# A change to a kernel

A Trainium2 kernel in raw Bass. Each change is traced through the code before it is run; then its result is given, and at the end why.

## The kernel

This version passes the check below. Parts that the changes do not touch are left out, as marked.

~~~python
from contextlib import ExitStack
import numpy as np
import concourse.bass as bass
from concourse import mybir
F32 = mybir.dt.float32
F32R = mybir.dt.float32r
ALU = mybir.AluOpType
ACT = mybir.ActivationFunctionType
AX = mybir.AxisListType
B, C, HH, WW = 32, 64, 16, 16
N = HH * WW
P = 128
Q = B // 2
NT = Q * 2 * 2
NH, HD = 8, C // 8
KS = 5
E, HID = 16, 128
H3 = 8
G = 4
QG = Q // G
# ... lines 21 to 36 left out
def stage_front(nc, sem, A, K, Xc, xn, wqkv, brow, rows2, wproj, rowk, sely, epsv, T, bp, mask, QKf, V, FM, S):
    with ExitStack() as st:
        def sb(name, shape, dt=F32):
            return st.enter_context(nc.sbuf_tensor(name, shape, dt))
        ps = st.enter_context(nc.psum_tensor("q_ps", [P, 8, BANK], F32))
# ... lines 42 to 70 left out
        small, big_w, x_in = sem("n_small"), sem("n_bigw"), [sem(f"n_x{g}") for g in range(G)]
# ... lines 72 to 75 left out
        own_v, own_p, zeroed = sem("n_ownv"), sem("n_ownp"), sem("n_zero")
        sely_in, turned, rowk_sb, band_ps = (sem("n_" + n) for n in ("sy", "tu", "rks", "bp"))
# ... lines 78 to 81 left out
        loaded, mask_in, own_q = sem("q_loaded"), sem("q_mask"), sem("q_own")
# ... lines 83 to 90 left out
        def rows(ap):
# ... lines 92 to 94 left out
        with nc.Block() as block:
            @block.sync
            def _(sp):
                sp.dma_start(sp_[:, 0, :], A["L1_conv_scale_param"].rearrange("a b c -> (a b) c").to_broadcast([P, C])
                             ).then_inc(scale_in, 16)
                for g in range(G):
                    sp.dma_start(Xc[:, g * QG:(g + 1) * QG, :], x_v[:, g * QG:(g + 1) * QG, :]).then_inc(x_in[g], 16)
                sp.wait_ge(zeroed, 1)
# ... lines 103 to 114 left out
                sp.dma_start(dwb[:], A["L1_conv_dwc_b"].rearrange("(a d) -> a d", a=1).to_broadcast([P, HD])
                             ).then_inc(loaded, 16)
# ... lines 117 to 119 left out
            def _(pe):
# ... lines 121 to 125 left out
                pe.wait_ge(turned, 1)
                pe.transpose(ps[:, 1, 0:P], w1[:].rearrange("p a c -> p (a c)"), K["ident"][:])
                pe.transpose(ps[:, 1, P:2 * P], w2[:].rearrange("p a c -> p (a c)"), K["ident"][:]).then_inc(wt_ready, 1)
# ... lines 129 to 187 left out
            def _(act):
# ... lines 189 to 193 left out
                act.dma_start(K["ident"][:], A["k_ident"]).then_inc(big_w, 16)
                for half in range(2):
                    act.dma_start(w1[0:C, half, :], A["L1_conv_Wq"]).then_inc(big_w, 16)
                    act.dma_start(w1[C:P, half, :], A["L1_conv_Wkv"][0:C, :]).then_inc(big_w, 16)
                    act.dma_start(w2[0:C, half, :], A["L1_conv_Wkv"][C:2 * C, :]).then_inc(big_w, 16)
                    act.dma_start(w3[C:P, half, :], A["L1_conv_Wproj"]).then_inc(big_w, 16)
# ... lines 200 to 250 left out
                for g in range(G):
# ... lines 252 to 260 left out
                    if g == G - 1:
                        act.wait_ge(loaded, 16)
# ... lines 263 to 281 left out
            def cube(eng, g):
                eng.wait_ge(squared, g + 1)
                eng.tensor_tensor(part(QKf, g), S[:, g % 2], part(QK, g), ALU.mult).then_inc(cubed, 1)
# ... lines 285 to 291 left out
            def _(pool):
                then = counter(pool, own_p)
                pool.memset(brow[:].bitcast(F32), 0.0).then_inc(zeroed, 1)
                pool.memset(wqkv[:], 0.0).then_inc(zeroed, 1)
                pool.memset(wproj[:], 0.0).then_inc(zeroed, 1)
                then(pool.memset(K["ones"][:].bitcast(F32), 1.0))
                pool.wait_ge(big_w, 16 * 12)
                pool.tensor_copy(w2[C:P].rearrange("p a (d h) -> p a d h", d=HD),
                                 w3[C:P].rearrange("p a (h d) -> p a d h", d=HD)).then_inc(turned, 1)
                pool.wait_ge(turned, 1)
# ... lines 302 to 329 left out
            def _(dve):
# ... lines 331 to 335 left out
                for g in range(G):
                    dve.wait_ge(x_in[g], 16)
# ... lines 338 to 371 left out
                dve.wait_ge(zeroed, 3)
# ... lines 373 to 383 left out
                dve.scalar_tensor_tensor(out=nmr[:], in0=gm[:, :, 0], scalar=-1.0, in1=rs[:],
                                         op0=ALU.mult, op1=ALU.mult).then_inc(norm_ready, 1)
# ... lines 386 to 390 left out
                for g in range(G + 3):
# ... lines 392 to 397 left out
                    if 0 <= g - 1 < G:
# ... lines 399 to 403 left out
                        dve.tensor_reduce(n2[:, r], rows(S[:, (g - 1) % 2]), AX.X, ALU.add).then_inc(norms, 1)
                        dve.wait_ge(sixth, g)
                        dve.tensor_reduce(n6[:, r], rows(S6[:, (g - 1) % 2]), AX.X, ALU.add).then_inc(norms, 1)
                    if 0 <= g - 2 < G:
# ... lines 408 to 410 left out
                        dve.tensor_tensor(n2[:, r], n2[:, r], n6[:, r], ALU.mult).then_inc(f_ready, 1)
                        scale(dve, g - 2, 0)
def stage_attend(nc, sem, A, K, Xc, QKf, V, FM, wproj, mask, X, WR, XD, zeros, zeroed, weights_in, pooling):
    with ExitStack() as st:
        def sb(name, shape, dt=F32):
            return st.enter_context(nc.sbuf_tensor(name, shape, dt))
        ps = st.enter_context(nc.psum_tensor("a_ps", [P, 8, BANK], F32))
# ... lines 418 to 425 left out
        HQ = Q // PARTS
# ... lines 427 to 433 left out
        with nc.Block() as block:
            @block.sync
            def _(sp):
# ... lines 437 to 439 left out
                for part in range(PARTS):
                    rows = XD[part].rearrange("(p a b) c -> p a (b c)", p=P, b=8)
                    sp.dma_start(rows, zeros[:].unsqueeze(1).to_broadcast(rows.shape)).then_inc(zeroed, 16)
            @block.tensor
            def _(pe):
# ... lines 445 to 469 left out
                def turn(q):
                    if q % HQ == 0:
                        pe.wait_ge(qt_ev, (q // HQ + 1) * HQ // 2)
                    if q >= 2:
                        pe.wait_ge(o_ready, q - 1)
                    pe.wait_ge(yf_ready, q + 1)
                    for par in range(2):
                        ins = pe.transpose(ps[:, 2 + q % 2, par * P:(par + 1) * P], yf[:, q % 2, par], K["ident"][:])
                    ins.then_inc(t_mm, 1)
# ... lines 479 to 518 left out
            def _(act):
# ... lines 520 to 523 left out
                def turned(q):
# ... lines 525 to 527 left out
                    act.copy(oT[:, q % 2].rearrange("p a n -> p (a n)"), ps[:, 2 + q % 2, 0:2 * P]).then_inc(o_ready, 1)
                def out(q):
                    act.wait_ge(pr_mm, q + 1)
                    act.copy(X[:, q], ps[:, 6 + q % 2, 0:2 * P].rearrange("p (a n) -> p a n", a=2)).then_inc(pr_ev, 1)
# ... lines 532 to 581 left out
            def _(dve):
                then = counter(dve, own_v)
                def state(q):
# ... lines 585 to 587 left out
                    dve.tensor_tensor(BD[:, q, :, C:C + NH], m[:, :, 0:NH],
                                      ps[:, 4 + q % 2, P:P + 1].unsqueeze(1).to_broadcast([P, 2, NH]),
                                      ALU.mult).then_inc(kv_ev, 1)
                def ratio(q):
# ... lines 592 to 597 left out
                    dve.tensor_tensor(y[:, q % 2].rearrange("p a (b d h) -> p (a b) d h", b=2, d=HD),
                                      nd[:, :, 0:C].rearrange("p a (d h) -> p a d h", d=HD),
                                      z[:, q % 2].unsqueeze(2).to_broadcast([P, 4, HD, NH]),
                                      ALU.mult).then_inc(y_ready, 1)
# ... lines 602 to 631 left out
class LayerNorm:
    def __init__(self, nc, sem, st, tag, X, out, done, room=None, sq=None):
        self.X, self.out, self.done = X, out, done
        self.xm = st.enter_context(nc.sbuf_tensor(tag + "xm", [P, Q, 2, 2 * C], F32))[:] if room is None else room
        self.sq = st.enter_context(nc.sbuf_tensor(tag + "sq", [P, 2, QG * 4 * C], F32))[:] if sq is None else sq
# ... lines 637 to 644 left out
    def rows(self, t, g):
# ... lines 646 to 673 left out
    def sum(self, dve, then, g):
        s = self.cols(self.mean, g)
        then(dve.tensor_reduce(s, self.rows(self.X, g), AX.X, ALU.add))
        dve.tensor_scalar(s, s, -1.0 / C, None, ALU.mult).then_inc(self.mean_done, 1)
    def variance(self, dve, then, g):
# ... lines 679 to 681 left out
        dve.tensor_scalar(s, s, 1.0 / C, 1e-5, ALU.mult, ALU.add).then_inc(self.var_done, 1)
    def normalize(self, dve, then, g):
        dve.wait_ge(self.sd_done, g + 1)
        then(dve.reciprocal(self.cols(self.r, g), self.cols(self.var, g)))
        for o, i, r in self.out(g):
            ins = dve.tensor_tensor(o, i, r, ALU.mult)
# ... lines 688 to 693 left out
    def part_vector(self, dve, then, part, more=lambda g: None):
# ... lines 695 to 699 left out
            more(g)
    def vector(self, dve, then):
        for g in range(G + 3):
            if g < G:
                self.sum(dve, then, g)
            if 0 <= g - 2 < G:
                self.variance(dve, then, g - 2)
# ... lines 707 to 715 stand in the diff
        return [(ln.rows(ln.xm if xn is None else xn, g), ln.rows(ln.xm, g), ln.r[:, g * k:(g + 1) * k].unsqueeze(2).to_broadcast([P, k, C]))]
    return out
class Pooling:
    def __init__(self, nc, sem, kept, K, X):
        def sb(name, shape, dt=F32):
            return kept.enter_context(nc.sbuf_tensor("p_" + name, shape, dt))
        start = len(sem.used)
        self.K, self.X = K, X
# ... lines 724 to 729 left out
        self.loaded, self.zeroed, self.normed, self.ht_mm, self.ht_ev, self.w_mm, self.w_ev = (
            sem("p_" + n) for n in ("loaded", "zero", "normed", "htm", "hte", "wm", "we"))
        self.fc_mm, self.tanh_done, self.e_mm, self.e_read, self.exp_in, self.exp_out, self.a_ready, self.spread = (
            sem("p_" + n) for n in ("fc", "tanh", "em", "er", "xi", "xo", "ar", "sp"))
        self.ln = LayerNorm(nc, sem, kept, "p_", X, plain_norm_out(lambda: self.ln, None), self.normed, room=0, sq=0)
        self.sems = sem.used[start:]
# ... lines 736 to 740 left out
    def load(self, sp, A):
        for k in range(2):
            sp.dma_start(self.wf[:, k, :], A["L2_attn_fc_w"]).then_inc(self.loaded, 16)
            sp.dma_start(self.fb[k * C:(k + 1) * C, :], A["L2_attn_fc_b"].rearrange("(c a) -> c a", a=1)
                         ).then_inc(self.loaded, 16)
        sp.wait_ge(self.zeroed, 1)
        for k in range(2):
            sp.dma_start(self.sw[k * C:(k + 1) * C, k:k + 1], A["L2_attn_score_w"].rearrange("(c a) -> c a", a=1)
                         ).then_inc(self.loaded, 16)
    def clear(self, pool):
        pool.memset(self.sw[:], 0.0).then_inc(self.zeroed, 1)
        pool.memset(self.wbd[:], 0.0).then_inc(self.zeroed, 1)
    def weights_tensor(self, pe, bank):
        pe.wait_ge(self.loaded, 96)
        pe.transpose(bank[:, 0:C], self.wf[:].rearrange("p a c -> p (a c)"), self.K["ident"][0:C, 0:C]).then_inc(self.w_mm, 1)
    def weights_vector(self, dve, bank):
        dve.wait_ge(self.w_mm, 1)
        dve.wait_ge(self.zeroed, 2)
        for b2 in range(2):
            rows = slice(b2 * C, b2 * C + C)
            dve.tensor_copy(self.wbd[rows, b2, :], bank[rows, 0:C]).then_inc(self.w_ev, 1)
        dve.memset(self.m[:, :, 0:1], -3e38)
        dve.memset(self.s[:, :, 0:1], 0.0)
    def turn(self, pe, k, banks):
        pe.wait_ge(self.normed, k // 2 + 1)
        if k >= 2:
            pe.wait_ge(self.ht_ev, k - 1)
        if k == 1:
            pe.wait_ge(self.w_ev, 2)
        q = k * 2 % (Q // PARTS)
        for u in range(4):
            ins = pe.transpose(banks[k % 2][:, u * P:(u + 1) * P], self.H[:, q + u // 2, u % 2, :], self.K["ident"][:])
        ins.then_inc(self.ht_mm, 1)
    def copy(self, act, k, banks):
        act.wait_ge(self.ht_mm, k + 1)
        act.copy(self.HT[:, k % 4 * 4:k % 4 * 4 + 4].rearrange("p a n -> p (a n)"), banks[k % 2]).then_inc(self.ht_ev, 1)
# ... lines 777 to 795 left out
    def spread_scalar(self, act, part):
        BP = B // PARTS
# ... lines 798 to 804 left out
    def soften(self, dve, then, part, bank):
        BP = B // PARTS
        b0, b1 = part * BP, (part + 1) * BP
# ... lines 808 to 810 left out
        dve.tensor_copy(e[:, :, b].rearrange("p a (q b) -> p a q b", b=2),
                        bank[:, 0:NT // PARTS].rearrange("p (q a b) -> p a q b", a=2, b=2)).then_inc(self.e_read, 1)
# ... lines 813 to 827 left out
        if part == 0:
            dve.tensor_tensor(co[:, :, 0, b], co[:, :, 0, b], s[:, :, past], ALU.mult).then_inc(self.a_ready, 1)
        else:
            then(dve.tensor_tensor(co[:, :, 0, b], co[:, :, 0, b], s[:, :, past], ALU.mult))
            then(dve.tensor_copy(self.first[:], co[:, :, 0, b0]))
            dve.memset(co[:, :, 0, b0:b0 + 1], 0.0).then_inc(self.a_ready, 1)
        dve.wait_ge(self.a_ready, part + 1)
    def accumulate(self, dve, then, part):
        BP, HQ = B // PARTS, Q // PARTS
        b0, b1 = part * BP, (part + 1) * BP
# ... lines 838 to 849 left out
        for par in range(2):
            rows = self.X[:, part * HQ:(part + 1) * HQ, par, :].rearrange("p q (b c) -> p q b c", b=2)
# ... lines 852 to 862 left out
    def scalar(self, act, ps, part):
        self.ln.part_scalar(act, part)
        for k in range(4 * part, 4 * part + 4):
            self.copy(act, k, (ps[:, 0], ps[:, 1]))
# ... lines 867 to 880 left out
        self.accumulate(dve, then, part)
PARTS = 2
BS = 256
TH = NT // PARTS
UNIT = 2
SB = 4
BSB = BS // SB
# ... lines 888 to 894 stand in the diff
        def sb(name, shape, dt=F32):
            return kept.enter_context(nc.sbuf_tensor(L + name, shape, dt))
        self.nc, self.A, self.K, self.X, self.L, self.WR, self.XD, self.YD = nc, A, K, X, L, WR, XD, YD
        self.mx = sb("mx", [P, PARTS, 6, TH])
        self.slot = sb("slot", [P, PARTS, 2, TH], I32)
        self.owner = sb("owner", [P, PARTS, NBLK], I32)
        self.gw, self.gb = sb("gw", [P, 2, E]), sb("gb", [P, E])
# ... lines 902 to 904 left out
        def sems(*names):
            return [sem(L + n) for n in names]
        self.g_zeroed, self.g_loaded, self.normed = sems("gz", "gl", "nm")
        self.tr_mm, self.tr_ev, self.lg_mm, self.lg_out, self.exp_in, self.exp_out = sems("tm", "te", "lm", "lv", "xi", "xo")
        self.counted, self.summed, self.ranked, self.owned, self.slotted = sems("cn", "sm", "rk", "ow", "sl")
        self.scattered = sems(*(f"sc{h}" for h in range(PARTS)))
        self.gathered = sems(*(f"ga{j}" for j in range(PARTS * 4)))
        self.ln = LayerNorm(nc, sem, kept, L, X, plain_norm_out(lambda: self.ln, None), self.normed, room=0, sq=0)
    def tiles_room(self, st, tag, parts):
        self.ln.xm = st.enter_context(self.nc.sbuf_tensor(self.L + tag + "xm", [P, len(parts) * Q // PARTS, 2, 2 * C], F32))[:]
        for part in parts:
            tiles = self.ln.xm.rearrange("p q a (b c) -> p (q a b) c", b=2)
            self.XN[part] = tiles[:, part % len(parts) * TH:(part % len(parts) + 1) * TH]
    def routing_room(self, st, tag, ps, sq=None, **lent):
        def sb(name, shape, dt=F32):
            if name in lent:
                return lent[name]
            return st.enter_context(self.nc.sbuf_tensor(self.L + tag + name, shape, dt))
        self.ps = ps
        self.ln.sq = sb("sq", [P, 2, QG * 4 * C])[:] if sq is None else sq
        self.XT = sb("xt", [P, 4, 4 * P])
        self.lg, self.key, self.one1 = sb("lg", [P, TH, E]), sb("key", [P, TH, E]), sb("one1", [P, TH, E])
        self.tot, self.cum, self.off = sb("tot", [P, E, TH], F32R), sb("cum", [P, E, TH], F32R), sb("off", [P, TH, E])
        self.nbk = sb("nbk", [P, E, TH * P // BS])
        self.blk = sb("blk", [P, 4, E])
        self.own = sb("own", [P, NBLK, E])
        self.ownf = sb("ownf", [P, NBLK])
        self.slotf = sb("slotf", [P, TH])
    def blocks_room(self, st, sem):
        def sb(name, shape, dt=F32):
            return st.enter_context(self.nc.sbuf_tensor(self.L + name, shape, dt))
# ... lines 936 to 951 stand in the diff
        sp.wait_ge(self.g_zeroed, 1)
        for k in range(2):
            sp.dma_start(self.gw[k * C:(k + 1) * C, k, :], self.A[self.L + "_gate_w"]).then_inc(self.g_loaded, 16)
        sp.dma_start(self.gb[:], self.A[self.L + "_gate_b"].rearrange("(a c) -> a c", a=1).to_broadcast([P, E])
                     ).then_inc(self.g_loaded, 16)
    def sync(self, sp):
        def load(n):
            part = n // NU
            if n % NU == 0:
# ... lines 961 to 974 stand in the diff
                    load(part * NU + n)
# ... lines 976 to 982 stand in the diff
            for t in range(TH):
                pool.indirect_dma_start(self.XD[part], bass.IndirectOffsetOnAxis(self.slot[:, part, k, t:t + 1], 0),
                                        self.XN[part][:, t], None
                                        ).then_inc(self.scattered[part], 16)
# ... lines 987 to 993 stand in the diff
                                        bass.IndirectOffsetOnAxis(self.slot[:, part, k, t:t + 1], 0)
                                        ).then_inc(self.gathered[part * 4 + t // (TH // 4)], 16)
    def route_tensor(self, pe, part, between=lambda: None):
        ps, K = self.ps, self.K
        for g in range(2):
            for k in range(4 * part + 2 * g, 4 * part + 2 * g + 2):
# ... lines 1000 to 1002 left out
                for u in range(4):
                    i = 8 * (k % 4) + 2 * u
                    ins = pe.transpose(ps[:, k % 2, u * P:(u + 1) * P],
                                       self.XN[part][:, i:i + 2].rearrange("p t c -> p (t c)"), K["ident"][:])
# ... lines 1007 to 1010 left out
            for i in range(TH // 4):
                pe.wait_ge(self.tr_ev, 4 * part + 2 * g + i // 4 + 1)
                ins = pe.matmul(ps[:, 2 + 2 * g, i * 2 * E:(i + 1) * 2 * E],
# ... lines 1014 to 1023 left out
        pe.matmul(ps[:, 7, 0:E], K["ones"][:], self.cum[:, :, TH - 1], start=True, stop=True).then_inc(self.ranked, 1)
        pe.wait_ge(self.slotted, 2 * part + 2)
    def blocks(self, n):
        return min(UNIT, MAXBLK - n % NU * UNIT)
    def experts(self, eng, engine, n, b0, b1):
        if n % NU == 0:
            eng.wait_ge(self.owned, n // NU + 1)
        owners = self.owner[0:1, n // NU, n % NU * UNIT + b0:n % NU * UNIT + b1]
        _, found = self.nc.values_load_multi_w_load_instructions(owners, engines=[engine], min_val=0, max_val=E - 1)
        return found
    def stage(self, eng, engine, copy, n, b0, b1, done):
        found = self.experts(eng, engine, n, b0, b1)
# ... lines 1036 to 1062 stand in the diff
                pe.wait_ge(self.y_out, n - 1)
            pe.wait_ge(self.prod, n + 1)
            for b in range(self.blocks(n)):
# ... lines 1066 to 1072 stand in the diff
            first, last = part * NU, (part + 1) * NU
# ... lines 1074 to 1080 stand in the diff
                    down(n, found.pop(n))
    def route_scalar(self, act, part, between=lambda: None):
        ln, ps = self.ln, self.ps
        if part not in self.normed_in_linear:
            ln.part_scalar(act, part)
        for k in range(4 * part, 4 * part + 4):
            act.wait_ge(self.tr_mm, k + 1)
            if part:
                act.wait_ge(self.lg_mm, 2 * part)
            act.copy(self.XT[:, k % 4], ps[:, k % 2, :]).then_inc(self.tr_ev, 1)
            if k % 4 == 1:
                between()
        act.wait_ge(self.exp_in, part + 1)
# ... lines 1094 to 1119 stand in the diff
    def route_vector(self, dve, then, part):
        nc, ln, ps, K, mx = self.nc, self.ln, self.ps, self.K, self.mx
        blk = self.blk
        TG = TH // 2
        full = [P, TG, E]
        iota = K["iota"][:, 0:E].unsqueeze(1).to_broadcast(full)
        m = mx[:, part]
        if part not in self.normed_in_linear:
# ... lines 1128 to 1138 left out
        for g in range(2):
            tiles = slice(g * TG, (g + 1) * TG)
# ... lines 1141 to 1161 left out
        dve.tensor_tensor_scan(self.cum[:].rearrange(flat), K["reset"][:], self.tot[:].rearrange(flat).bitcast(F32), 0.0,
                               ALU.mult, ALU.add).then_inc(self.summed, 1)
# ... lines 1164 to 1168 left out
        n_e = ps[:, 7, 0:E].unsqueeze(2)
        nb = self.nbk.shape[2]
        then(dve.tensor_tensor(self.nbk[:], n_e.to_broadcast([P, E, nb]),
                               K["fill"][:, 0:nb].unsqueeze(1).to_broadcast([P, E, nb]), ALU.is_gt))
        then(dve.tensor_reduce(blk[:, 0], self.nbk[:], AX.X, ALU.add))
        then(dve.tensor_tensor_scan(blk[:, 1], K["ones"][:, 0:E].bitcast(F32), blk[:, 0], 0.0, ALU.mult, ALU.add))
        then(dve.tensor_tensor(blk[:, 2], blk[:, 1], blk[:, 0], ALU.subtract))
        then(dve.tensor_scalar(blk[:, 3], blk[:, 2], float(BS), None, ALU.mult))
        then(dve.tensor_tensor(self.off[:], ps[:, 6, :].rearrange("p (e t) -> p t e", e=E),
                               blk[:, 3].unsqueeze(1).to_broadcast([P, TH, E]), ALU.add))
        for k, one in ((0, self.one1), (1, self.key)):
            then(dve.tensor_tensor(self.lg[:], one[:], self.off[:], ALU.mult))
            then(dve.tensor_reduce(self.slotf[:], self.lg[:], AX.X, ALU.add))
            dve.tensor_copy(self.slot[:, part, k], self.slotf[:]).then_inc(self.slotted, 1)
            dve.wait_ge(self.slotted, 2 * part + k + 1)
        wide_b = [P, NBLK, E]
        then(dve.tensor_tensor(self.own[:], blk[:, 1].unsqueeze(1).to_broadcast(wide_b),
                               K["iota"][:, 0:NBLK].unsqueeze(2).to_broadcast(wide_b), ALU.is_le))
        then(dve.tensor_reduce(self.ownf[:], self.own[:], AX.X, ALU.add))
        then(dve.tensor_scalar(self.ownf[:], self.ownf[:], float(E - 1), None, ALU.min))
        dve.tensor_copy(self.owner[:, part], self.ownf[:]).then_inc(self.owned, 1)
    def vector(self, dve, then, between=lambda part, i: None):
        ps = self.ps
        def product(n):
# ... lines 1193 to 1215 stand in the diff
                result(n)
                between(part, n - first)
    def combine(self, dve, then, part):
        for j in range(4):
            self.combine_quarter(dve, then, part, j)
    def combine_quarter(self, dve, then, part, j):
        TQ = TH // 4
        dve.wait_ge(self.gathered[part * 4 + j], 16 * 2 * TQ)
        t0 = part * TH + j * TQ
        x = self.X[:].rearrange("p q a (b c) -> p (q a b) c", b=2)[:, t0:t0 + TQ]
        for k in range(2):
            y = self.GY[part][:, k, j * TQ:(j + 1) * TQ]
            share = self.mx[:, part, 4 + k, j * TQ:(j + 1) * TQ].unsqueeze(2).to_broadcast([P, TQ, C])
            then(dve.tensor_tensor(y, y, share, ALU.mult))
            then(dve.tensor_tensor(x, x, y, ALU.add))
class LinearFront:
    def __init__(self, nc, sem, kept, K, X):
        def sb(name, shape):
            return kept.enter_context(nc.sbuf_tensor("l_" + name, shape, F32))
        start = len(sem.used)
        self.K = K
# ... lines 1237 to 1240 left out
        self.ln = LayerNorm(nc, sem, kept, "l_", X, self.out, self.normed,
                            room=self.xT[:].rearrange("p b n -> p (b n)").rearrange("p (q a c) -> p q a c", a=2, c=2 * C))
        self.sems = sem.used[start:]
    def out(self, g):
        k, ln = NT // G, self.ln
        pairs = []
        for par in range(2):
            src = ln.xm[:, g % 2 * QG:(g % 2 + 1) * QG, par, :].rearrange("p q (b c) -> p q b c", b=2)
# ... lines 1249 to 1260 left out
    def tokens(self, act, ps, g):
        for k in (2 * g, 2 * g + 1):
            act.wait_ge(self.xt_mm, k + 1)
            for u in range(2):
                b0 = (4 * k + 2 * u) % (B // PARTS)
                ins = act.copy(self.xT[:, b0:b0 + 2].rearrange("p b (j m) -> p b j m", j=4),
                               ps[:, k % 2, 2 * u * P:2 * (u + 1) * P].rearrange("p (b m j) -> p b j m", b=2, j=4))
            ins.then_inc(self.xt_ev, 1)
# ... lines 1269 to 1273 left out
def stage_mixture(nc, sem, mix, routes, scatters, ready, weights_in, front=None, pooling=None, later=lambda sp: None):
    with ExitStack() as st:
        ps = st.enter_context(nc.psum_tensor(mix.L + "ps", [P, 8, BANK], F32))
        mix.blocks_room(st, sem)
        if routes:
            mix.tiles_room(st, "m", range(PARTS))
            mix.routing_room(st, "m", ps[:])
        mix.ps = ps[:]
        with nc.Block() as block:
# ... lines 1283 to 1296 left out
            def _(pe):
                for part in routes:
                    if part:
                        pe.wait_ge(mix.tr_ev, 4 * part)
                        pe.wait_ge(mix.lg_out, 2 * part)
                        pooling.tensor(pe, ps, part)
                    mix.route_tensor(pe, part)
# ... lines 1304 to 1310 stand in the diff
            def _(act):
                def norms(part, i):
                    if part and i == 18:
                        front.ln.square(act, 0)
                    if part and i == 20:
                        front.ln.root(act, 0)
                for part in routes:
# ... lines 1318 to 1320 left out
                act.wait_ge(*weights_in)
                if front:
                    mix.scalar(act, norms)
                    front.tokens(act, ps, 0)
# ... lines 1325 to 1327 left out
            def _(dve):
                then = counter(dve, mix.own_v)
                def rows(part, i):
                    if part and i in (8, 15, 22):
                        mix.combine_quarter(dve, then, 0, i // 7 - 1)
                    if part and i == 16:
                        front.ln.sum(dve, then, 0)
# ... lines 1335 to 1346 left out
                dve.wait_ge(*weights_in)
# ... lines 1348 to 1352 left out
def load_linear(sp, A, LW, loaded):
    weights = A["L3_attn_qkv_w"].rearrange("c (s a h d) -> s a c h d", s=2, a=2, d=C)
    bias = A["L3_attn_qkv_b"].rearrange("(s a h d) -> s a d h", s=2, a=2, d=C)
    for k in range(2):
        rows = slice(k * C, (k + 1) * C)
        for s in range(2):
            for a in range(2):
                sp.dma_start(LW["wraw"][rows, s, :, a, :], weights[s, a]).then_inc(loaded, 16)
        sp.dma_start(LW["bq"][rows], bias[0, k], allow_slow_non_contiguous=True).then_inc(loaded, 16)
        sp.dma_start(LW["bv"][rows], bias[1, k], allow_slow_non_contiguous=True).then_inc(loaded, 16)
        sp.dma_start(LW["lb"][rows], A["L3_attn_lunchbox"]).then_inc(loaded, 16)
        sp.dma_start(LW["praw"][rows], A["L3_attn_proj_w"].rearrange("(j d) o -> d j o", d=C)).then_inc(loaded, 16)
        sp.dma_start(LW["pbias"][rows], A["L3_attn_proj_b"].rearrange("(o a) -> o a", a=1)).then_inc(loaded, 16)
    sp.wait_ge(loaded, 16 * 18)
def stage_linear(nc, sem, A, K, X, WR, weights_in, LW, mix, mix_next, front):
    SCALE = 1.0 / 8.0
    BC = 4
    NC3 = B // BC
    KP = NC3 // PARTS
    BP = B // PARTS
    BG = B // G
    HP = H3 // 2
    with ExitStack() as st:
        def sb(name, shape, dt=F32):
            return st.enter_context(nc.sbuf_tensor("l_" + name, shape, dt))
        ps = st.enter_context(nc.psum_tensor("l_ps", [P, 8, BANK], F32))
        ln, xT, sx, xt_ev, sx_ready = front.ln, front.xT, front.sx, front.xt_ev, front.sx_ready
# ... lines 1380 to 1382 left out
        ls = sb("ls", [P, 1])
        gain = sb("gain", [P, HP, B])
        vg = sb("vg", [P, 2, 2, HP, BC * P])
        oT = sb("oT", [P, 2, BC, 2, 2, HP, 16])
        own_v, w_ready, g_mm, gained = (sem("l_" + n) for n in ("ov", "wr", "gm", "gd"))
        v_mm, v_ev, o_mm, o_ev, t_mm, t_ev = (sem("l_" + n) for n in ("vm", "ve", "om", "oe", "tm", "te"))
        def lend(t, a, b):
# ... lines 1390 to 1396 stand in the diff
            def _(sp):
                mix_next.load_gate(sp)
                load_weights(sp, A, "L3_ffn", WR, weights_in)
            @block.gpsimd
            def _(pool):
                mix.gather(pool, PARTS - 1, False)
                mix_next.scatter(pool, 0)
            @block.tensor
            def _(pe):
                def channel_major(k):
                    pe.wait_ge(v_ev, 2 * (HP * (k // 2 * 2) - 1))
                    front.channel_major(pe, ps, k)
# ... lines 1409 to 1414 left out
                def value(k, h):
# ... lines 1416 to 1420 left out
                    for par in range(2):
                        rows = slice(par * C, (par + 1) * C)
# ... lines 1423 to 1438 left out
                def turn(k, step):
                    b, par = step // 2, step % 2
                    if step == 0:
                        pe.wait_ge(o_ev, 4 * (k + 1))
                        if k % KP == 1:
                            pe.wait_ge(gained, k // 2 + 2)
                        if k >= 2:
                            pe.wait_ge(t_ev, 2 * (k - 1))
                    ins = pe.matmul(ps[:, 6 + k % 2, step * C:(step + 1) * C],
                                    oT[:, k % 2, b, par].rearrange("p a h m -> p (a h m)"), twin[:], start=True, stop=True)
                    if step == 7:
                        ins.then_inc(t_mm, 1)
                def half(part):
# ... lines 1452 to 1488 left out
            def _(act):
                def out_rows(k):
# ... lines 1491 to 1495 left out
                    for a in range(2):
                        rows = slice(a * C, (a + 1) * C)
                        src = ps[rows, 4 + k % 2, :].rearrange("p (h b m a) -> p a h b m", h=HP, b=BC, a=2)
                        for par in range(2):
                            act.activation(oT[rows, k % 2, :, par, a].rearrange("p b h m -> p h b m"),
                                           src[:, par], ACT.Identity, bias=pbias[rows]).then_inc(o_ev, 1)
# ... lines 1502 to 1532 left out
            def _(dve):
# ... lines 1534 to 1538 left out
                def weights():
                    then(dve.memset(pwb[:], 0.0))
                    for k in range(2):
                        rows = slice(k * C, (k + 1) * C)
                        dve.tensor_copy(pwb[rows, :, k, :], praw[rows]).then_inc(w_ready, 1)
                    dve.tensor_tensor(twin[:], K["ident"][:, 0:C], K["ident"][:, C:P], ALU.add).then_inc(w_ready, 1)
# ... lines 1545 to 1548 left out
                def gains(g):
# ... lines 1550 to 1553 left out
                    dve.tensor_scalar(gain[:, :, b], gain[:, :, b], ls[:], None, ALU.mult).then_inc(gained, 1)
                    dve.wait_ge(gained, g + 1)
                def value(k, h):
# ... lines 1557 to 1559 left out
                    for par in range(2):
                        dve.wait_ge(v_mm, 2 * n + par + 1)
                        dve.scalar_tensor_tensor(
# ... lines 1563 to 1565 left out
                            op0=ALU.add, op1=ALU.mult).then_inc(v_ev, 1)
# ... lines 1567 to 1645 left out
                mix_next.route_vector(dve, then, 1)
def stage_last(nc, sem, K, X, out, mix, scatters, ready, weights_in):
    with ExitStack() as st:
        ps = st.enter_context(nc.psum_tensor(mix.L + "ps", [P, 8, BANK], F32))
        mix.blocks_room(st, sem)
        mix.ps = ps[:]
        Y = st.enter_context(nc.sbuf_tensor("o_y", [P, Q, N], F32))
        mm, ev, stored, added = (sem("o_" + n) for n in ("mm", "ev", "st", "ad"))
        out_v = out.rearrange("(q b) c y w -> (b c) q (y w)", b=2)
        with nc.Block() as block:
            @block.gpsimd
            def _(pool):
                pool.wait_ge(*ready)
                for part in scatters:
                    mix.scatter(pool, part)
                for part in range(PARTS):
                    mix.gather(pool, part, True)
            @block.tensor
# ... lines 1664 to 1670 stand in the diff
                        pe.wait_ge(ev, k - 3)
                    pe.wait_ge(added, 4 * (k + 1))
                    for u in range(4):
                        ins = pe.transpose(ps[:, k % 4, u * P:(u + 1) * P], X[:, 2 * k + u // 2, u % 2, :], K["ident"][:])
                    ins.then_inc(mm, 1)
            @block.scalar
            def _(act):
                act.wait_ge(*weights_in)
                mix.scalar(act)
                for k in range(Q // 2):
                    act.wait_ge(mm, k + 1)
                    act.copy(Y[:, 2 * k:2 * k + 2].rearrange("p q (n a) -> p q a n", a=2),
                             ps[:, k % 4, :].rearrange("p (q a n) -> p q a n", q=2, a=2)).then_inc(ev, 1)
            @block.vector
            def _(dve):
                then = counter(dve, mix.own_v)
                dve.wait_ge(*weights_in)
# ... lines 1688 to 1692 left out
            def _(sp):
                mix.sync(sp)
                for k in range(Q // 2):
                    sp.wait_ge(ev, k + 1)
                    sp.dma_start(out_v[:, 2 * k:2 * k + 2, :], Y[:, 2 * k:2 * k + 2, :]).then_inc(stored, 16)
                sp.wait_ge(stored, 16 * (Q // 2))
def build(nc, A, out):
    with ExitStack() as ctx:
        def sb(name, shape, dt=F32):
            return ctx.enter_context(nc.sbuf_tensor(name, shape, dt))
# ... lines 1703 to 1706 left out
        sem.used = used
# ... lines 1708 to 1711 left out
        X = sb("X", [P, Q, 2, 2 * C])
        K = {"ident": sb("ident", [P, P]), "iota": sb("iota", [P, NBLK]),
             "fill": sb("fill", [P, TH * P // BS]), "reset": sb("reset", [P, E * TH]),
             "upper": sb("upper", [P, P], F32R), "ones": sb("ones", [P, P], F32R)}
        XD = [nc.dram_tensor(f"blocks_x{h}", (NBLK * BS, C), F32, kind="Internal").ap() for h in range(PARTS)]
        YD = [nc.dram_tensor(f"blocks_y{h}", (NBLK * BS, C), F32, kind="Internal").ap() for h in range(PARTS)]
        zeroed, weights_in = nc.alloc_semaphore(name="zeroed"), nc.alloc_semaphore(name="weights_in")
        pooling = Pooling(nc, sem, ctx, K, X)
        with ExitStack() as st:
            def tmp(name, shape, dt=F32):
                return st.enter_context(nc.sbuf_tensor(name, shape, dt))
# ... lines 1723 to 1728 left out
            with ExitStack() as st2:
# ... lines 1730 to 1737 left out
                stage_front(nc, sem, A, K, Xc, xn, wqkv, brow, rows2, wproj, rowk, sely, epsv, T, bp, mask, QKf, V, FM,
                            S=X[:].rearrange("p (g q) a c -> p g (q a c)", g=2))
            WR = ctx.enter_context(nc.sbuf_tensor("WR", [P, E, WC], F32, side="right"))
            zeros = ctx.enter_context(nc.sbuf_tensor("zeros", [P, 4 * P], F32, side="right"))
            stage_attend(nc, sem, A, K, Xc, QKf, V, FM, wproj, mask, X, WR, XD, zeros, zeroed, weights_in, pooling)
        reuse(keep=pooling.sems)
        LW = {name: sb("lw_" + name, [P] + shape) for name, shape in (
            ("wraw", [2, H3 // 2, 2, C]), ("praw", [H3, C]), ("pbias", [1]), ("bq", [H3 // 2]), ("bv", [H3 // 2]), ("lb", [32]))}
        GY = [sb(f"gy{part}", [P, 2, TH, C]) for part in range(PARTS)]
        mix1 = Mixture(nc, sem, ctx, A, K, X, "L2_ffn", WR, XD, YD, GY)
# ... lines 1748 to 1754 stand in the diff
        mix2.tiles_room(ctx, "l", range(PARTS))
# ... lines 1756 to 1762 stand in the diff
        for j in range(4):
            n = (r % C) * 4 + j
            jj, ii = np.float32(n % WW) / np.float32(WW - 1), np.float32(n // WW) / np.float32(HH - 1)
            pos[:, j, r] = (jj, ii, np.float32(1) - jj, np.float32(1) - ii, 1)
    pairs = np.kron(np.eye(P // 2), np.full((2, 2), 0.5)).astype(np.float32)
    mask = np.kron(np.eye(2), np.kron(np.ones((HD, HD)), np.eye(NH))).astype(np.float32)
    selx = np.zeros((KS, KS, WW, KS, WW), np.float32)
# ... lines 1770 to 1778 left out
    return {
        "k_pos": pos, "k_pairs": pairs, "k_mask": mask, "k_ident": np.eye(P, dtype=np.float32),
        "k_selx": selx.reshape(KS * KS, WW, KS * WW), "k_sely": sely.reshape(KS * WW, 2, -1),
        "k_iota": np.tile(np.arange(NBLK, dtype=np.float32), (P, 1)),
        "k_fill": np.tile(np.arange(TH * P // BS, dtype=np.float32) * BS, (P, 1)),
        "k_reset": np.tile((np.arange(E * TH) % TH > 0).astype(np.float32), (P, 1)),
# ... lines 1785 to 1791 left out
def kernel(**inputs):
# ... lines 1793 to 1795 left out
    arrays, A = {}, {}
    for name, a in [(n, inputs[n]) for n in _INS] + list(shape_constants().items()):
        a = np.ascontiguousarray(a)
        arrays[f"in_{name}"] = a
        A[name] = nc.dram_tensor(f"in_{name}", a.shape, mybir.dt.from_np(a.dtype), kind="ExternalInput").ap()
# ... lines 1801 to 1804 left out
~~~

## The check

Each version is built for the chip and then run in the instruction-level simulator with its race detector on. The run must end, and the outputs must be finite and agree with the reference within bounds. A version can fail by a data race, a semaphore race, a deadlock, NaN or inf, wrong values, a read of memory that it has not written, or a refusal by the build. The simulator fills memory that was never written with NaN and refuses most reads of bytes that still belong to an earlier tile.

## Change 1, to the kernel above

~~~diff
--- before.py
+++ after.py
@@ -707,9 +707,13 @@
             if 0 <= g - 3 < G:
                 self.normalize(dve, then, g - 3)
 def load_weights(sp, A, L, WR, loaded):
-    for k, w in enumerate(("_w1", "_w2")):
-        sp.dma_start(WR[k * C:(k + 1) * C, :, 0:HID], A[L + w].rearrange("e d h -> d e h")).then_inc(loaded, 16)
-    sp.dma_start(WR[:, :, HID:WC], A[L + "_w3"].rearrange("e h o -> h e o")).then_inc(loaded, 16)
+    for ch in range(2):
+        for k, w in enumerate(("_w1", "_w2")):
+            src = A[L + w][:, ch * RG:(ch + 1) * RG, :].rearrange("e d h -> d e h")
+            c0 = (2 * ch + k) * HID
+            for a in range(4):
+                sp.dma_start(WR[a * RG:(a + 1) * RG, :, c0:c0 + HID], src).then_inc(loaded, 16)
+    sp.dma_start(WR[:, :, UP:WC], A[L + "_w3"].rearrange("e h o -> h e o")).then_inc(loaded, 16)
 def plain_norm_out(ln_of, xn):
     def out(g):
         ln, k = ln_of(), NT // G
@@ -888,7 +892,10 @@
 MAXBLK = 2 * TH * P // BS + E - 1
 NU = -(-MAXBLK // UNIT)
 NBLK = NU * UNIT
-WC = HID + C
+RG = 32
+WR_LOADS = 16 * 17
+UP = 4 * HID
+WC = UP + C
 I32 = mybir.dt.int32
 class Mixture:
     def __init__(self, nc, sem, kept, A, K, X, L, WR, XD, YD, GY):
@@ -936,16 +943,16 @@
         def sems(*names):
             return [sem(self.L + n) for n in names]
         self.xb = sb("xb", [P, 4, SB * C])
-        self.xc = sb("xc", [P, 2, 2, 2, P])
-        self.wr = sb("wr", [P, 3, UNIT, HID])
+        self.xt = sb("xtok", [P, 2, 2, 2, 2, RG])
+        self.wr = sb("wr", [P, 3, 2, 2, HID])
         self.gate = sb("gate", [P, 2, UNIT * BS])
         self.hid = sb("hid", [P, 2, UNIT, 2, P])
         self.yb = sb("yb", [P, 4, SB * C])
         self.own_v, = sems("ov")
         self.x_in, self.stored = (sems(*(f"{n}{j}" for j in range(4))) for n in ("xl", "ys"))
         self.w_dve, = sems("wv")
-        self.turned, self.xc_out, self.up, self.silu, self.prod, self.down, self.y_out = sems(
-            "bt", "bx", "bu", "si", "pr", "bd", "yo")
+        self.turned, self.up, self.silu, self.prod, self.down, self.y_out = sems(
+            "bt", "bu", "si", "pr", "bd", "yo")
     def clear_gate(self, dve):
         dve.memset(self.gw[:], 0.0).then_inc(self.g_zeroed, 1)
     def load_gate(self, sp):
@@ -961,14 +968,14 @@
                 sp.wait_ge(self.scattered[part], 16 * 2 * TH)
             if n >= 4:
                 sp.wait_ge(self.turned, n - 3)
-            rows = self.XD[part].rearrange("(n p s) c -> n p (s c)", p=P, s=SB)
-            sp.dma_start(self.xb[:, n % 4], rows[n % NU]).then_inc(self.x_in[n % 4], 16)
+            rows = self.XD[part].rearrange("(n a s i h) c -> n a i s (h c)", a=4, s=2, i=RG, h=2)
+            for s in range(2):
+                sp.dma_start(self.xb[:, n % 4, s * P:(s + 1) * P], rows[n % NU, :, :, s]).then_inc(self.x_in[n % 4], 16)
         def store(n):
             sp.wait_ge(self.y_out, n + 1)
-            rows = self.YD[n // NU].rearrange("(n b p s h) c -> n s p b (h c)", b=UNIT, p=BSB, s=2, h=2)
-            for s in range(2):
-                sp.dma_start(rows[n % NU, s], self.yb[s * BSB:(s + 1) * BSB, n % 4].rearrange("p (b x) -> p b x", b=UNIT)
-                             ).then_inc(self.stored[n % 4], 16)
+            rows = self.YD[n // NU].rearrange("(n b p h) c -> n p b (h c)", b=UNIT, p=P, h=2)
+            sp.dma_start(rows[n % NU], self.yb[:, n % 4].rearrange("p (b x) -> p b x", b=UNIT)
+                         ).then_inc(self.stored[n % 4], 16)
         for part in range(PARTS):
             for n in range(NU + 4):
                 if n < NU:
@@ -976,7 +983,7 @@
                 if n >= 4:
                     store(part * NU + n - 4)
         for j in range(4):
-            sp.wait_ge(self.stored[j], 32 * ((PARTS * NU + 3 - j) // 4))
+            sp.wait_ge(self.stored[j], 16 * ((PARTS * NU + 3 - j) // 4))
     def scatter(self, pool, part):
         for k in range(2):
             pool.wait_ge(self.slotted, 2 * part + k + 1)
@@ -987,7 +994,7 @@
     def gather(self, pool, part, wait):
         if wait:
             for j in range(4):
-                pool.wait_ge(self.stored[j], 32 * (((part + 1) * NU + 3 - j) // 4))
+                pool.wait_ge(self.stored[j], 16 * (((part + 1) * NU + 3 - j) // 4))
         for t in range(TH):
             for k in range(2):
                 pool.indirect_dma_start(self.GY[part][:, k, t], None, self.YD[part],
@@ -1036,27 +1043,24 @@
         if n >= 3:
             eng.wait_ge(self.up, n - 2)
         for b in range(b0, b1):
-            ins = copy(self.wr[:, n % 3, b], self.WR[:, bass.ds(found[b - b0], 1), 0:HID].rearrange("p a w -> p (a w)"))
+            rows = slice(b * BSB, (b + 1) * BSB)
+            ins = copy(self.wr[rows, n % 3].rearrange("p c w h -> p (c w h)"),
+                       self.WR[rows, bass.ds(found[b - b0], 1), 0:UP].rearrange("p a w -> p (a w)"))
         ins.then_inc(done, 1)
     def tensor(self, pe):
         ps, K = self.ps, self.K
-        def turn(n):
-            if n >= 2:
-                pe.wait_ge(self.xc_out, n - 1)
-            pe.wait_ge(self.x_in[n % 4], 16 * (n // 4 + 1))
-            for s in range(2):
-                ins = pe.transpose(ps[:, n % 2, s * P:(s + 1) * P], self.xb[:, n % 4, s * P:(s + 1) * P], K["ident"][:])
-            ins.then_inc(self.turned, 1)
         def up(n):
-            pe.wait_ge(self.xc_out, n + 1)
+            pe.wait_ge(self.turned, n + 1)
             pe.wait_ge(self.w_dve, n + 1)
-            if n >= 2:
-                pe.wait_ge(self.prod, n - 1)
-            for b in range(self.blocks(n)):
-                for w in range(2):
-                    rows = slice(w * C, (w + 1) * C)
-                    ins = pe.matmul(ps[:, 2 + n % 2 * 2 + w, b * BS:(b + 1) * BS], self.wr[rows, n % 3, b, :],
-                                    self.xc[rows, n % 2, :, :, b * BSB:(b + 1) * BSB], start=True, stop=True)
+            if n >= 1:
+                pe.wait_ge(self.prod, n)
+            for w in range(2):
+                c0 = w * P
+                for ch in range(2):
+                    for a in range(2 * self.blocks(n)):
+                        rows = slice(a * RG, (a + 1) * RG)
+                        ins = pe.matmul(ps[:, a, c0:c0 + P], self.wr[rows, n % 3, ch, w],
+                                        self.xt[rows, n % 2, :, :, ch].rearrange("p s h i -> p h s i"), start=(ch == 0), stop=(ch == 1))
             ins.then_inc(self.up, 1)
         def down(n, found):
             if n >= 2:
@@ -1066,7 +1070,7 @@
                 for half in range(2):
                     c0 = (2 * b + half) * C
                     ins = pe.matmul(ps[:, 6 + n % 2, c0:c0 + C], self.hid[:, n % 2, b, half],
-                                    self.WR[:, bass.ds(found[b], 1), HID:WC], start=True, stop=True)
+                                    self.WR[:, bass.ds(found[b], 1), UP:WC], start=True, stop=True)
             ins.then_inc(self.down, 1)
         found = {}
         for part in range(PARTS):
@@ -1074,7 +1078,6 @@
             for n in range(first - 2, last):
                 if n + 2 < last:
                     found[n + 2] = self.experts(pe, mybir.EngineType.PE, n + 2, 0, UNIT)
-                    turn(n + 2)
                 if first <= n + 1 < last:
                     up(n + 1)
                 if n >= first:
@@ -1094,26 +1097,15 @@
         act.activation(self.mx[:, part, 3], self.mx[:, part, 2], ACT.Exp).then_inc(self.exp_out, 1)
     def scalar(self, act, between=lambda part, i: None):
         ps = self.ps
-        def tokens(n):
-            act.wait_ge(self.turned, n + 1)
-            if n >= 2:
-                act.wait_ge(self.up, n - 1)
-            for to in range(2):
-                for half in range(2):
-                    ins = act.copy(self.xc[to * C:(to + 1) * C, n % 2, half].rearrange("p s n -> p (s n)"),
-                                   ps[half * C:(half + 1) * C, n % 2, 0:2 * P])
-            ins.then_inc(self.xc_out, 1)
         def silu(n):
             act.wait_ge(self.up, n + 1)
             if n >= 2:
                 act.wait_ge(self.prod, n - 1)
-            bank = 2 + n % 2 * 2
-            act.activation(self.gate[:, n % 2], ps[:, bank, :], ACT.Silu).then_inc(self.silu, 1)
+            c0 = 0
+            act.activation(self.gate[:, n % 2].rearrange("p (a t) -> p a t", t=P), ps[:, 0:4, c0:c0 + P], ACT.Silu).then_inc(self.silu, 1)
         for part in range(PARTS):
             first, last = part * NU, (part + 1) * NU
             for n in range(first - 2, last):
-                if n + 2 < last:
-                    tokens(n + 2)
                 if first <= n + 1 < last:
                     silu(n + 1)
                 between(part, n - first)
@@ -1193,23 +1185,35 @@
             dve.wait_ge(self.silu, n + 1)
             if n >= 2:
                 dve.wait_ge(self.down, n - 1)
-            bank = 2 + n % 2 * 2
-            dve.tensor_tensor(self.hid[:, n % 2].rearrange("p b h c -> p (b h c)"), self.gate[:, n % 2],
-                              ps[:, bank + 1, :], ALU.mult).then_inc(self.prod, 1)
+            c0 = P
+            for b in range(UNIT):
+                parts = "p a (h x) -> p a h x"
+                ins = dve.tensor_tensor(
+                    self.hid[:, n % 2, b].rearrange("p h (a x) -> p a h x", a=2),
+                    self.gate[:, n % 2].rearrange("p (a t) -> p a t", t=P)[:, 2 * b:2 * b + 2].rearrange(parts, h=2),
+                    ps[:, 2 * b:2 * b + 2, c0:c0 + P].rearrange(parts, h=2), ALU.mult)
+            ins.then_inc(self.prod, 1)
         def result(n):
             dve.wait_ge(self.down, n + 1)
             if n >= 4:
-                dve.wait_ge(self.stored[n % 4], 32 * (n // 4))
+                dve.wait_ge(self.stored[n % 4], 16 * (n // 4))
             dve.tensor_copy(self.yb[:, n % 4], ps[:, 6 + n % 2, 0:SB * C]).then_inc(self.y_out, 1)
         def weights(n):
             self.stage(dve, mybir.EngineType.DVE, dve.tensor_copy, n, 0, UNIT, self.w_dve)
+        def turn(n):
+            dve.wait_ge(self.x_in[n % 4], 32 * (n // 4 + 1))
+            if n >= 2:
+                dve.wait_ge(self.up, n - 1)
+            dve.transpose(self.xt[:, n % 2].rearrange("p s h c i -> p (s h c i)"), self.xb[:, n % 4]).then_inc(self.turned, 1)
         for part in range(PARTS):
             first, last = part * NU, (part + 1) * NU
             for n in range(first, first + 2):
+                turn(n)
                 weights(n)
             product(first)
             for n in range(first, last):
                 if n + 2 < last:
+                    turn(n + 2)
                     weights(n + 2)
                 if n + 1 < last:
                     product(n + 1)
@@ -1304,7 +1308,7 @@
                 pe.wait_ge(*weights_in)
                 mix.tensor(pe)
                 if front:
-                    pe.wait_ge(mix.xc_out, PARTS * NU)
+                    pe.wait_ge(mix.prod, PARTS * NU)
                     front.channel_major(pe, ps, 0)
                     front.channel_major(pe, ps, 1)
             @block.scalar
@@ -1390,7 +1394,8 @@
             return t[:, a * TH * E:(a + 1) * TH * E].rearrange("p (x y) -> p x y", x=b)
         vgf = vg[:].rearrange("p k a h n -> p (k a h n)")
         mix_next.normed_in_linear = range(PARTS)
-        mix_next.routing_room(st, "l", ps[:],
+        mix_next.routing_room(st, "l", ps[:], xt=vgf[:, 4 * TH * E:8 * TH * E].rearrange("p (k n) -> p k n", k=4),
+                              own=vgf[:, 8 * TH * E:8 * TH * E + NBLK * E].rearrange("p (n e) -> p n e", e=E),
                               **{name: lend(vgf, k, TH) for k, name in enumerate(("lg", "key", "one1", "off"))})
         with nc.Block() as block:
             @block.sync
@@ -1664,7 +1669,7 @@
             def _(pe):
                 pe.wait_ge(*weights_in)
                 mix.tensor(pe)
-                pe.wait_ge(mix.xc_out, PARTS * NU)
+                pe.wait_ge(mix.prod, PARTS * NU)
                 pe.wait_ge(mix.prod, PARTS * NU)
                 for k in range(Q // 2):
                     if k >= 4:
@@ -1748,7 +1753,7 @@
         front = LinearFront(nc, sem, ctx, K, X)
         pooling.room(*(GY[part][:, k].rearrange("p t c -> p (t c)") for part in range(PARTS) for k in range(2)))
         lw_in = sem("lw_in")
-        stage_mixture(nc, sem, mix1, range(PARTS), range(PARTS), (zeroed, 16 * PARTS), (weights_in, 48), front,
+        stage_mixture(nc, sem, mix1, range(PARTS), range(PARTS), (zeroed, 16 * PARTS), (weights_in, WR_LOADS), front,
                       pooling, lambda sp: load_linear(sp, A, LW, lw_in))
         reuse(keep=mix1.gathered + front.sems)
         mix2 = Mixture(nc, sem, ctx, A, K, X, "L3_ffn", WR, XD, YD, GY)
@@ -1756,7 +1761,7 @@
         kept = list(used)
         stage_linear(nc, sem, A, K, X, WR, weights_in, LW, mix1, mix2, front)
         reuse(keep=[s for s in kept if s not in mix1.gathered])
-        stage_last(nc, sem, K, X, out, mix2, range(1, PARTS), (zeroed, 16 * PARTS), (weights_in, 96))
+        stage_last(nc, sem, K, X, out, mix2, range(1, PARTS), (zeroed, 16 * PARTS), (weights_in, 2 * WR_LOADS))
 def shape_constants():
     pos = np.zeros((5, 4, P), np.float32)
     for r in range(P):
~~~

### Trace

1. Hunks in order.
- `load_weights`: 16 DMAs into `WR` columns 0:512 plus one for `_w3`, on `loaded`.
- Constants: `RG=32`, `WR_LOADS=272`, `UP=512`, `WC=576` (was 192).
- `blocks_room`: `xc` becomes `xt` [P,2,2,2,2,32]; `wr` becomes [P,3,2,2,128]; `xc_out` goes.
- `load`: two DMAs on `x_in[n%4]`. `store`: one DMA on `stored[n%4]`. The waits on `stored` go from 32 to 16 per unit.
- `stage`: copies 64-partition slices of `WR` into `wr`.
- `tensor`: PE `turn` removed; `up` uses four 32-row tiles, banks 0..3, and waits `prod >= n`; `down` reads `UP:WC`.
- `scalar`: `tokens` removed; `silu` reads `ps[:, 0:4, 0:128]`.
- `vector`: `product` reads `ps[:, 2b:2b+2, 128:256]`; new `turn` with `dve.transpose`.
- `stage_mixture` and `stage_last`: `xc_out` wait becomes `prod`; `weights_in` targets 272 and 544.
- `stage_linear`: `xt` and `own` lent from `vg`.

2. Constants. Q=16, NT=64, TH=32, MAXBLK=2·32·128/256+15=47, NU=24, NBLK=48, BSB=64. `blocks(n)=min(2,47-46)=1` at n=23 and n=47, the last unit of each part, else 2. The old target 48 was three DMAs; now 2·2·4+1=17 DMAs give 272, and 544 after the second load. The counts agree.

3. SBUF space. `WR` grows from 16·192·4=12,288 B to 16·576·4=36,864 B a partition, +24,576 B, from `stage_attend` onward. `xc` 4,096 B becomes `xtok` 2,048 B; `wr` goes from 3,072 B to 6,144 B: +1,024 B. In `stage_linear` lending returns 8,192 B (`xt`) and 3,072 B (`own`), so the net there is +13,312 B.
Printed tensors in `stage_mixture`: X 16,384; K 3,840; WR 36,864; zeros 2,048; LW about 6,300; GY 32,768; mix1 about 2,400; `l_sq` 8,192; blocks room 8,192+2,048+6,144+4,096+4,096+8,192=32,768; tiles 16,384; routing about 37,400. That is about 195,400 B. `xT` of the front (8,192 to 16,384 B) and the Pooling buffers are on lines left out. The Trainium skill, SBUF — State Buffer, gives 224 KiB a partition, about 208 KiB (212,992 B) after the DMA scratch. The total cannot be formed; it lies near the limit. `stage_attend` buffers are also left out.

4. Lent room. `vgf` has 2·2·4·512=8,192 elements. Lent: 0..2,048 (four tensors), `xt` 2,048..4,096, `own` 4,096..4,864. In bounds and disjoint. Is `vg` still in use when routing writes them? `XT` is written by `act.copy` in `route_scalar`, after `tr_mm`; `own` by DVE in `route_vector`. `vg` shape is [k%2, a, h, n]: elements 0..4,096 are slot 0, 4,096..8,192 slot 1. `xt` stays in slot 0 beside `lg`, but is written earlier than `lg` and by another engine; `own` is the first loan in slot 1. The lines that write and read `vg` (1563-1565, 1423-1438) and the place of the routing calls (1452-1645) are left out, so order is not shown. Routing of part 0 needs only chunks k=0..3, while chunks 4..7 also use `vg`; a conflict is possible and is left open.

5. Load layout. XD rows: n·512 + a·128 + s·64 + i·2 + h, with n=24: 12,288 = 48·256. Source `rows[n,:,:,s]` is [4,32,128], destination [128,128]: partition a·32+i, columns s·128+(h c). Element counts match. Block b holds a=2b, 2b+1. `turn` waits `x_in >= 32·(n//4+1)`: 32 at n=0, 64 at n=4, 384 at n=47. The next pair on that semaphore is held by `turned >= n-3`, so only one pair is in flight.

6. Transpose. The Trainium skill, VectorE: DVE Perf Modes, says the DVE transposes 32×32 blocks separately. `xb` columns are (s,h,ch,32); after it partition a·32+j holds channel ch·32+j, column (s,h,ch,i). That matches `xt` "p s h c i". `xt[n%2]` reuse waits `up >= n-1`, which is `up(n-2)` complete.

7. Weights. `WR[a·32+j, e, (2ch+k)·128+h] = w_k[e, ch·32+j, h]`, matching `wr` "c w h". Copy b writes partitions 64b..64b+63 from expert `found[b]`, tiles a=2b, 2b+1. Start partitions 0 and 64 agree on both sides; the register offset is in a free dim. Reuse waits `up >= n-2`.

8. `up` matmuls. Stationary [32,128], moving [32, h,s,i] =128 columns, output bank a. Row tile a starts at partition 32a for both operands and writes its own bank, so no two row tiles share a bank. Per bank: w=0 start, w=0 stop, w=1 start, w=1 stop; the second start clears bits after the first group closed, and data stays. Before overwriting, PE waits `prod >= n`; `product(n-1)` waited `silu >= n`, so both readers are done. `silu(n)` waits `up >= n+1`, `product(n)` waits `silu >= n+1`: ACT and DVE never meet on banks 0..3.

9. Token order. Bank a column (h,s,i). `hid[b,h,(a',x)]` with x=s·32+i is token row b·256+a'·128+s·64+2i+h = b·256+2p+h, with p=a'·64+x. The store "(n b p h)" writes row b·256+2p+h from `yb` (b,half,c). Equal.

10. Last unit of a part, n=23. `up` writes banks 0,1 only; `silu` reads banks 0..3 and `product` banks 2,3 columns 128:256. Were those written? `up(22)` wrote both column ranges of banks 2,3 in the same `ps`, so they are stale and finite; `down` uses b=0 only. `yb` copy of columns 128:256 reads what `down(21)` left.

11. Deadlock check. DVE order: turn0, w0, turn1, w1, product0, turn2, w2, product1, result0. PE: up0, up1, down0, up2. up0 needs turned 1, w_dve 1. product0 needs silu0. up1 needs prod 1: given. turn2 needs up ≥1. product1 needs silu1 after up1. down0 needs prod 1. up2 needs turned 3 and prod 2, both before result0. SP load(4) needs turned 1; store(0) follows load(4). At the boundary turn24 needs up ≥23, and load 24 follows stores 20..23, which need result23, issued before turn24. up24 needs prod 24. No cycle.

12. Removed blocks. PE `turn` took waits on `xc_out` and `x_in`; `tokens` took `turned` and `up`. These moved to step 5 and 6. First use of banks 0..3 after routing: `route_tensor` ends with `pe.wait_ge(self.slotted, 2*part+2)`, downstream of the reads of banks 0, 1, 2, 4. `prod >= 48` frees banks 0..3 before `channel_major` and the final transposes. `stored` per slot: 12 stores, 16·((48+3-j)//4)=192.

13. Weighing. The unit loop holds in values, counts and bank order; its riskiest access, `up` overwriting banks 0..3, is closed by `pe.wait_ge(self.prod, n)`. Two matters stay open. The space total meets the build first: +25,600 B in `stage_mixture`, already within the printed 195 KB, with the front's `xT` and the pooling tensors uncounted, and +13,312 B in `stage_linear`. The loan of `vg` could race later. Space would fail on every schedule and before any run, so the forecast leans to a refusal by the build for lack of SBUF, with a pass the next most likely outcome.

Verdict before the run: the build refuses it (chance of passing: 35 in 100).

### Result

The version passed the check. It also gave the right result on a Trainium2 chip.

## Why change 1 passed

A near version failed with a data race:

~~~text
PsumBankConflict: PSUM bank conflict (core 0): Activation READ(L2_ffnps) and the earlier PE WRITE(L2_ffnps) both use PSUM bank 0, partitions 0-31, and nothing orders them: the earlier instruction is PE instruction #535 and engine Activation is only synchronized with PE instructions through #526.
Prior Instruction I-2713 :  PE Matmult out=[dt.float32@L2_ffnps_set+384:[[4096, 128], [1, 128]]] in=[dt.float32@L2_ffnxtok_set+256:[[512, 32], [64, 2], [128, 2], [1, 32]], dt.float32@L2_ffnwr_set+640:[[1536, 32], [1, 128]]] start_tensor_calc=True stop_tensor_calc=False tile_size=(32, 128) tile_position=(0, 0) 
[cut]
~~~

From that version to this one:

~~~diff
--- before.py
+++ after.py
@@ -1053,8 +1053,8 @@
             pe.wait_ge(self.turned, n + 1)
             pe.wait_ge(self.w_dve, n + 1)
-            if n >= 2:
-                pe.wait_ge(self.prod, n - 1)
+            if n >= 1:
+                pe.wait_ge(self.prod, n)
             for w in range(2):
-                c0 = n % 2 * 2 * P + w * P
+                c0 = w * P
                 for ch in range(2):
                     for a in range(2 * self.blocks(n)):
@@ -1102,5 +1102,5 @@
             if n >= 2:
                 act.wait_ge(self.prod, n - 1)
-            c0 = n % 2 * 2 * P
+            c0 = 0
             act.activation(self.gate[:, n % 2].rearrange("p (a t) -> p a t", t=P), ps[:, 0:4, c0:c0 + P], ACT.Silu).then_inc(self.silu, 1)
         for part in range(PARTS):
@@ -1186,5 +1186,5 @@
             if n >= 2:
                 dve.wait_ge(self.down, n - 1)
-            c0 = n % 2 * 2 * P + P
+            c0 = P
             for b in range(UNIT):
                 parts = "p a (h x) -> p a h x"
~~~

The tight spot is PSUM banks 0..3. `up(n)` writes all four, one per 32-row tile (banks 0 and 1 only in the last unit of a part), while `silu` (ScalarE) and `product` (VectorE) read them. The line `pe.wait_ge(self.prod, n)` keeps this right: `product(n-1)` itself waited `silu >= n`, so both readers are finished before `up(n)` starts.

The deciding rule comes from the Trainium skill, PSUM — Partial Sum Buffer: two engines collide on one bank and quadrant even at disjoint columns, so guarding goes by bank and quadrant, not by address. The message applies the same rule.

The near version alternated columns, `c0 = n % 2 * 2 * P + w * P`, and kept `prod, n - 1` for `n >= 2`. I-2713 writes at +384 = 256+128, with `xtok` +256 and `wr` +640 = 512+128: an odd unit, w=1, ch=0, likely `up(1)`. An `up` of two blocks has 16 matmuls, and #535 is the ninth after #526, which fits that position if #526 ends `up(0)`. The ScalarE read is likely `silu(0)`, which waits only `up >= 1`. It reads columns 0:128 and the matmul writes 384:512, both in bank 0.

The original kernel was safe with `prod, n - 1` because `ps[:, 2 + n % 2 * 2 + w]` alternated whole banks. The near version on a chip: not run.

The trace in hindsight. Step 8 closed the real risk correctly; steps 3 and 13 lost the forecast. Step 3 said "The total cannot be formed; it lies near the limit", and step 13 ranked that unformed total first.

The sum was also inflated. `xb` and `yb` are `[P, 4, SB * C]`, 4·256·4 = 4,096 B each, not 8,192, so the blocks room is 24,576 B, not 32,768. Routing adds to 33,344 B, not "about 37,400"; the printed `mix1` tensors are 2,624 B, not 2,400. The printed total is 183,332 B, not 195,400, leaving about 29,500 B under about 212,800 B for the unprinted tensors. The printed shapes gave no refusal, only an unknown.

The second suspicion, the `vg` loan of step 4, stands unchanged in the passing version, and the race detector reported nothing there. The counts in steps 2, 5, 9 and 12 recount correctly.

To carry over. When matmul outputs of successive units move into the same PSUM banks, check that the writer waits for every ScalarE and VectorE reader of that bank and quadrant, since alternating columns does not separate them. Recount each shape in an SBUF sum, and do not rank a total that cannot be formed above a trace that closed.
